# A change to a kernel

A Trainium2 kernel in raw Bass. Each change is traced through the code before it is run; then its result is given, and at the end why.

## The inputs

From the reference program:

~~~python
kernel_name = 'mk_flamingo_gated_d2_seqx_r8_112fb4'
~~~

The reference program's inputs, by name, type and shape:

~~~text
x: float32 [64, 64, 128]
ctx_1024: float32 [64, 64, 128]
g_xattn: float32 [2]
g_ffn: float32 [2]
L0_xattn_wq: float32 [128, 128]
L0_xattn_wk: float32 [128, 128]
L0_xattn_wv: float32 [128, 128]
L0_xattn_wo_w: float32 [128, 128]
L0_xattn_wo_b: float32 [128]
L0_ffn_gate_w: float32 [64, 128]
L0_ffn_gate_bias: float32 [64]
L0_ffn_Wg: float32 [64, 88, 128]
L0_ffn_Wu: float32 [64, 88, 128]
L0_ffn_Wd: float32 [64, 128, 88]
L0_ffn_Sg: float32 [176, 128]
L0_ffn_Su: float32 [176, 128]
L0_ffn_Sd: float32 [128, 176]
L1_xattn_W_q: float32 [128, 128]
L1_xattn_b_q: float32 [128]
L1_xattn_W_k: float32 [128, 128]
L1_xattn_b_k: float32 [128]
L1_xattn_W_v: float32 [128, 128]
L1_xattn_b_v: float32 [128]
L1_xattn_W_o: float32 [128, 128]
L1_xattn_b_o: float32 [128]
L1_ffn_Wg: float32 [128, 8]
L1_ffn_W1: float32 [8, 128, 512]
L1_ffn_b1: float32 [8, 512]
L1_ffn_W2: float32 [8, 512, 128]
L1_ffn_b2: float32 [8, 128]
~~~

## The kernel

This version passes the check below. Parts that the changes do not touch are left out, as marked.

~~~python
import numpy as np
from contextlib import ExitStack
import concourse.bass as bass
from concourse import mybir
ALU = mybir.AluOpType
ACT = mybir.ActivationFunctionType
AX = mybir.AxisListType
F32 = mybir.dt.float32
F32R = mybir.dt.float32r
BF16 = mybir.dt.bfloat16
P = 128
BATCH, SEQ, D = 64, 64, 128
TOK = BATCH * SEQ
HEADS, HD = 16, 8
EPS = 1e-5
MASKED = -1e30
# ... lines 17 to 22 stand in the diff
SHARED = 176
RSCALE = 2.5
ROUTED0 = E0 * I0
ROWS0 = ROUTED0 + SHARED
E1, F1 = 8, 512
# ... lines 28 to 30 left out
C_ID, C_ID2, C_VM, C_JM, C_HM, C_COS, C_SIN, C_BAND, C_TRI, C_END = (
# ... lines 32 to 56 left out
def build(nc, A, out):
    x_dram = A["x"].rearrange("b s d -> (b s) d").rearrange("(t p) d -> p t d", p=P)
    out_dram = out.rearrange("b s d -> (b s) d").rearrange("(t p) d -> p t d", p=P)
    with ExitStack() as ctx:
        def sb(name, shape, dt=F32):
            return ctx.enter_context(nc.sbuf_tensor(name, shape, dt))
        def sem(name):
            return ctx.enter_context(nc.semaphore(name))
        bank = [ctx.enter_context(nc.psum_tensor(f"bank{i}", [P, 512], F32)) for i in range(8)]
        score = bank[0:4]
        w0, w1, w2, w3 = bank[4:8]
        x = sb("x", [P, TOK])
        xn2T = sb("xn2T", [P, TOK])
        rwT = sb("rwT", [P, TOK], F32R)
        cst = sb("cst", [P, C_END])
# ... lines 72 to 79 left out
        mhalf = sb("mhalf", [P, 2])
        idle = sb("idle", [P, 48])
        wq = sb("wq", [P, 2, 2 * P])
        wv = sb("wv", [P, P])
# ... lines 84 to 86 left out
        bcol = sb("bcol", [P, 2])
        bq4 = sb("bq4", [P, 4])
# ... lines 89 to 91 left out
        bvm = sb("bvm", [P, P])
        ctxT = sb("ctxT", [P, 2, GB, 2, SEQ])
        st = sb("st", [P, 2, 2, 6])
        mv = sb("mv", [P, 2, 2, 2])
        ve = sb("ve", [P, 2, 2])
        rs = sb("rs", [P, 2, 2])
        xn = sb("xn", [P, 2, 2, P])
        xnT = sb("xnT", [P, 2, GTOK])
        rope = sb("rope", [P, 4, GTOK])
        qr = sb("qr", [P, GTOK])
        qm = sb("qm", [P, 2, GB, 4, SEQ])
        kr = sb("kr", [P, 2, GTOK])
        vm = sb("vm", [P, 2, GB, STRIPS, VW])
        nmax = sb("nmax", [P, 4, 8], F32R)
        work = sb("work", [P, 4, 512])
        work2 = sb("work2", [P, 3, 512])
        rden = sb("rden", [P, 2, GB, 2])
        rdm = sb("rdm", [P, 2, GB, 2, 2])
        on = sb("on", [P, 2, GB, P])
# ... lines 111 to 119 stand in the diff
        sc = sb("sc", [P, 2 * E0])
        choice = sb("choice", [P, 2 * E0])
# ... lines 122 to 145 left out
            S["ctx"] = [sem(f"ctx_loaded{L}_{i}") for i in range(2)]
# ... lines 147 to 151 left out
        def first(value, n):
            return isinstance(value, int) and value == n
        held = {}
        def hold(eng, semaphore, value):
            eng.wait_ge(semaphore, value)
            if not isinstance(value, int):
                n = held.setdefault((eng.engine, semaphore.name), len(held))
                if eng.engine == mybir.EngineType.Pool:
                    eng.tensor_tensor(idle[:, n:n + 1], mhalf[:, 0:1], mhalf[:, 1:2], ALU.add)
# ... lines 161 to 176 stand in the diff
            S = layers[0]
            def small(L, S):
                pre = f"L{L}_"
                sp.dma_start(gates[:, 0:2], A["g_xattn"].rearrange("(a n) -> a n", a=1).to_broadcast([P, 2])).then_inc(S["weights"], 16)
                sp.dma_start(gates[:, 2:4], A["g_ffn"].rearrange("(a n) -> a n", a=1).to_broadcast([P, 2])).then_inc(S["weights"], 16)
                for n, s in enumerate(("q", "k")):
                    src = A[pre + "w" + s]
                    sp.dma_start(wq[:, n, 0:src.shape[1]], src).then_inc(S["weights"], 16)
                sp.dma_start(wv[:], A[pre + "wv"]).then_inc(S["weights"], 16)
                sp.dma_start(wo[:], A[pre + "wo"]).then_inc(S["weights"], 16)
# ... lines 187 to 217 left out
        def _(pe):
            ident = cst[:, C_ID:C_ID + P]
            def attention(L):
                S = layers[L]
                pe.wait_ge(s_setup, 3)
# ... lines 223 to 243 stand in the diff
                                           start=False, stop=False, skip_group_check=True)
                        mm.then_inc(S["scores"], 1)
                    def shift(u):
                        pe.wait_ge(S["max_done"], M * 4 + (u + 1))
# ... lines 248 to 305 stand in the diff
                            mm = pe.matmul(w[:, h * GTOK:(h + 1) * GTOK], wq[:, n, h * P:(h + 1) * P], rhs,
# ... lines 307 to 382 stand in the diff
                chunks = (46, 32)[L]
                routed = (44, 32)[L]
                pe.wait_ge(s_ffw, (4 * 16, 9 * 16)[L])
                pe.wait_ge(s_sel, 16 * (L + 1))
                pe.wait_ge(S["x2_kept"], GROUPS)
                pe.wait_ge(S["rt_copied"], GROUPS)
                pe.wait_ge(S["x2t_copied"], GROUPS)
                pe.wait_ge(S["o_done"], GROUPS * 4)
                with pe.Fori(0, FGROUPS) as g:
# ... lines 392 to 395 left out
                    def down(c):
                        rows = SHARED // 2 if (L == 0 and c >= routed) else P
# ... lines 398 to 427 left out
                    for t in range(4):
                        mm = pe.transpose(bank[7][:, t * P:(t + 1) * P], ysb[:, t * P:(t + 1) * P], cst[:, C_ID:C_ID + P])
                    mm.then_inc(S["yt"], 1)
# ... lines 431 to 435 left out
        def _(act):
            for L in range(2):
                S = layers[L]
# ... lines 439 to 513 stand in the diff
                with act.Fori(0, FGROUPS) as g:
                    for c in range(chunks):
                        rows = SHARED // 2 if (L == 0 and c >= routed) else P
# ... lines 517 to 519 left out
                        if L == 0:
                            act.activation(work[0:rows, c % 2, :], bank[c % 2][0:rows, :], ACT.Silu).then_inc(S["act"], 1)
                        else:
                            act.activation(work[:, c % 2, :], bank[c % 2][:, :], ACT.Gelu_apprx_tanh,
                                           bias=b1[:, c:c + 1]).then_inc(S["act"], 1)
# ... lines 525 to 527 left out
        def _(dve):
# ... lines 529 to 531 left out
            dve.tensor_copy(band[:], cst[:, C_BAND:C_BAND + 64]).then_inc(s_setup, 1)
            dve.wait_ge(s_x, 64)
            dve.tensor_copy(vm[:, :, :, :, 32:34].rearrange("p a b s c -> p (a b s) c"),
                            cst[:, C_JM:C_JM + 2].unsqueeze(1).to_broadcast([P, 2 * GB * STRIPS, 2])).then_inc(s_ones, 1)
            for L in range(2):
                S = layers[L]
                E = (E0, E1)[L]
                dve.wait_ge(S["tanh"], 1)
                dve.tensor_scalar(gbo[:], brow[:, 0, :], gates[:, L:L + 1], None, ALU.mult)
                if L:
# ... lines 542 to 550 stand in the diff
                        a.then_inc(S["stats"], 1)
                        hold(dve, S["stats"], j + 1)
                        for t in range(2):
                            a = dve.bn_aggr(mv[:, par, t, :], st[:, par, t, :])
                        a.then_inc(S["varp"], 1)
                    def norm_apply():
                        dve.wait_ge(S["rstd"], j * 2 + 2)
                        for t in range(2):
                            a = dve.tensor_scalar(xn[:, par, t, :], x[:, bass.ds(j * GTOK + t * P, P)],
                                                  mv[:, par, t, 0:1], rs[:, par, t:t + 1], ALU.subtract, ALU.mult)
                        a.then_inc(S["xn"], 1)
                    def max_rows(u):
                        dve.wait_ge(S["scores"], M * 4 + (u + 1))
# ... lines 564 to 590 stand in the diff
                                                  cst[:, C_COS + 64 * h:C_COS + 64 * h + 64].unsqueeze(1).to_broadcast([P, GB, 64]),
# ... lines 592 to 600 stand in the diff
                        dve.wait_ge(S["y"], B + 1)
                        dve.wait_ge(S["xb"], B + 1)
                        xs = x[:, bass.ds(B * GTOK, GTOK)]
                        dve.scalar_tensor_tensor(xs, w1[:, 0:GTOK], gates[:, L:L + 1], xb[:, par, :], ALU.mult, ALU.add).then_inc(S["resid"], 1)
                        hold(dve, S["resid"], B + 1)
                        for t in range(2):
                            a = dve.bn_stats(st2[:, t, :], x[:, bass.ds(B * GTOK + t * P, P)])
# ... lines 608 to 638 stand in the diff
                        steps = (10, 5)[L]
                        n = [0]
# ... lines 641 to 664 left out
                        link(dve.scalar_tensor_tensor(wt, wt, (RSCALE, 1.0)[L], wsum[:].unsqueeze(2).to_broadcast([P, 2, E]),
                                                      ALU.mult, ALU.mult))
                        link(dve.tensor_copy(kept, ws))
                        dve.tensor_copy(parts[:, :, 0, :], kept.bitcast(F32).rearrange("p (t e) -> p t e", e=E))
# ... lines 669 to 713 stand in the diff
                dve.wait_ge(S["pt_copied"], GROUPS * 4)
                with dve.Fori(0, FGROUPS) as g:
                    k0 = g * chunks
                    def weigh(c):
# ... lines 718 to 724 left out
                        src = work[:, 2 + c % 2, :] if L == 0 else work[:, c % 2, :]
                        dve.tensor_tensor(work2[:, c % 3, :], src, bank[4 + c % 2][:, :], ALU.mult).then_inc(S["hid"], 1)
                    for c in range(chunks):
                        if L == 0:
                            rows = SHARED // 2 if c >= routed else P
# ... lines 730 to 741 left out
                    dve.scalar_tensor_tensor(xs, bank[7][:, :], gates[:, 2 + L:3 + L], xs, ALU.mult, ALU.add).then_inc(S["x_done"], 1)
                dve.wait_ge(S["x_done"], FGROUPS)
        @block.gpsimd
        def _(pool):
            pool.memset(mhalf[:], -0.5).then_inc(s_half, 1)
            pool.dma_start(sel[:], A["sel0"]).then_inc(s_sel, 16)
            pool.wait_ge(s_half, 1)
            for L in range(2):
                S = layers[L]
# ... lines 751 to 792 stand in the diff
                        vi = val[:, t * 8:t * 8 + 8].unsqueeze(2).to_broadcast([P, 8, 8])
                        gt = cmp[:, 0, t * 64:t * 64 + 64].rearrange("p (i j) -> p i j", j=8)
# ... lines 795 to 806 left out
                def route0(B):
                    n = [0]
                    def link(ins):
                        n[0] += 1
                        ins.then_inc(S["route_p"], 1)
                        hold(pool, S["route_p"], B * 14 + n[0])
                    link(pool.tensor_tensor(gsum[:], gtop[:, :, 0], gtop[:, :, 1], ALU.add))
                    ranks(link, gsum)
                    link(pool.tensor_scalar(rank[:], rank[:], float(TOPG0), None, ALU.is_lt))
                    if not first(B, 0):
                        pool.wait_ge(S["route_v"], B)
                    pool.tensor_tensor(masked[:].rearrange("p (g e) -> p g e", e=8), choice[:].rearrange("p (g e) -> p g e", e=8),
                                       rank[:].unsqueeze(2).to_broadcast([P, 16, 8]), ALU.mult).then_inc(S["p2v"], 1)
                    assert n[0] == 14, n[0]
                def route1(B):
                    n = [0]
                    def link(ins):
                        n[0] += 1
                        ins.then_inc(S["route_p"], 1)
                        hold(pool, S["route_p"], B * 12 + n[0])
                    ranks(link, sg)
                    if not first(B, 0):
                        hold(pool, S["route_v"], B)
                    pool.tensor_scalar(masked[:, 0:16], rank[:], 2.0, None, ALU.is_lt).then_inc(S["p2v"], 1)
                    assert n[0] == 12, n[0]
# ... lines 832 to 835 left out
    I = {k: np.asarray(v) for k, v in inputs.items()}
# ... lines 837 to 867 left out
~~~

## The check

Each version is built for the chip and then run in the instruction-level simulator with its race detector on. The run must end, and the outputs must be finite and agree with the reference within bounds. A version can fail by a data race, a semaphore race, a deadlock, NaN or inf, wrong values, a read of memory that it has not written, or a refusal by the build. The simulator fills memory that was never written with NaN and refuses most reads of bytes that still belong to an earlier tile.

## Change 1, to the kernel above

~~~diff
--- before.py
+++ after.py
@@ -17,6 +17,7 @@
 GB = 4
 GTOK = GB * SEQ
 GROUPS = TOK // GTOK
+LAGS = 8
 STRIPS = 4
 VW = 34
 E0, I0, TOPK0, NG0, TOPG0 = 64, 88, 8, 8, 4
@@ -111,9 +112,9 @@
         aT = sb("aT", [P, GTOK])
         xb = sb("xb", [P, 2, GTOK])
         st2 = sb("st2", [P, 2, 6])
-        mv2 = sb("mv2", [P, 2, 2])
-        ve2 = sb("ve2", [P, 2])
-        rs2 = sb("rs2", [P, 2])
+        mv2 = sb("mv2", [P, 2, 2, 2])
+        ve2 = sb("ve2", [P, 2, 2])
+        rs2 = sb("rs2", [P, 2, 2])
         xn2 = sb("xn2", [P, 2, P])
         ysb = sb("ysb", [P, FTOK])
         sg = sb("sg", [P, 2 * E0])
@@ -161,16 +162,15 @@
                 else:
                     eng.tensor_copy(idle[:, n:n + 1], cst[:, 0:1])
         def slots(eng, step):
-            for j in range(4):
-                step(j, j % 2, True, j >= 1, j >= 2, j >= 3)
-            with eng.Fori(0, (GROUPS - 6) // 2) as i:
+            def has_group(j):
+                return [0 <= j - lag < GROUPS for lag in range(LAGS)]
+            for j in range(LAGS):
+                step(j, j % 2, *has_group(j))
+            with eng.Fori(0, (GROUPS - LAGS) // 2) as i:
                 for h in range(2):
-                    step(i * 2 + 4 + h, h, True, True, True, True)
-            for j in (GROUPS - 2, GROUPS - 1):
-                step(j, j % 2, True, True, True, True)
-            step(GROUPS, 0, False, True, True, True)
-            step(GROUPS + 1, 1, False, False, True, True)
-            step(GROUPS + 2, 0, False, False, False, True)
+                    step(i * 2 + LAGS + h, h, *has_group(LAGS))
+            for j in range(GROUPS, GROUPS + LAGS - 1):
+                step(j, j % 2, *has_group(j))
         @block.sync
         def _(sp):
             sp.dma_start(cst[:], A["cst"]).then_inc(s_const, 16)
@@ -223,21 +223,23 @@
                 pe.wait_ge(S["weights"], N_SMALL[L])
                 if L:
                     pe.wait_ge(layers[0]["x_done"], FGROUPS)
-                def step(j, par, f, m, b, r):
-                    fp, mp = par, 1 - par
-                    M, B, R = j - 1, j - 2, j - 3
+                def step(j, par, n, f, m, v, b, c, r, k):
+                    F, M, V, B, C, K = j - 1, j - 2, j - 3, j - 4, j - 5, j - 7
+                    odd = 1 - par
+                    def peeled(*js):
+                        return isinstance(j, int) and j in js
                     def scores(u):
                         if u == 0:
                             pe.wait_ge(S["k_done"], M + 1)
                             pe.wait_ge(S["q_masked"], M + 1)
-                        if not first(j, 1):
+                        if not first(M, 0):
                             pe.wait_ge(S["probs"], M * 4 + (u - 3))
                         rows = slice(32 * u, 32 * u + 32)
                         for bb in range(GB):
                             for p in range(2):
                                 c = (bb * 2 + p) * SEQ
-                                mm = pe.matmul(score[u][:, c:c + SEQ], qm[rows, mp, bb, 2 * p:2 * p + 2, :],
-                                               kr[rows, mp, bb * SEQ:(bb + 1) * SEQ],
+                                mm = pe.matmul(score[u][:, c:c + SEQ], qm[rows, par, bb, 2 * p:2 * p + 2, :],
+                                               kr[rows, par, bb * SEQ:(bb + 1) * SEQ],
                                                start=(bb == 0 and p == 0), stop=False, skip_group_check=True)
                         if L == 0:
                             mm = pe.matmul(score[u][:, :], idb[:], band[:].unsqueeze(1).to_broadcast([P, 8, 64]),
@@ -248,58 +250,32 @@
                         pe.matmul(score[u][:, :], idr[:], nmax[:, u, :].unsqueeze(2).to_broadcast([P, 8, 64]),
                                   start=False, stop=True, skip_group_check=True).then_inc(S["shifted"], 1)
                     def turn(u):
-                        pe.wait_ge(S["probs"], M * 4 + (u + 1))
-                        w = (w0, w1)[u % 2]
-                        if u == 0:
-                            if f:
-                                pe.wait_ge(S["xt_copied"], j + 1)
-                            else:
-                                pe.wait_ge(S["v_masked"], GROUPS)
-                        if u == 1 and b:
-                            pe.wait_ge(S["resid"], B + 1)
-                        if u == 2:
-                            pe.wait_ge(S["pt_copied"], M * 4 + 1)
-                        if u == 3:
-                            if b:
-                                pe.wait_ge(S["lg_read"], B + 1)
-                            else:
-                                pe.wait_ge(S["pt_copied"], M * 4 + 2)
+                        pe.wait_ge(S["probs"], V * 4 + (u + 1))
+                        w = (w0, w3, w3, w3)[u]
+                        if u == 0 and not (isinstance(j, int) and j - 2 >= GROUPS):
+                            pe.wait_ge(S["k_read"], j - 1)
+                        if u == 1 and k:
+                            pe.wait_ge(S["rt_copied"], K + 1)
                         for bb in range(GB):
                             mm = pe.transpose(w[:, bb * P:(bb + 1) * P], work[:, u, bb * P:(bb + 1) * P], ident)
                         mm.then_inc(S["pt"], 1)
                     def values(u):
-                        pe.wait_ge(S["pt_copied"], M * 4 + (u + 1))
-                        w = (w3, w2)[u % 2]
+                        pe.wait_ge(S["pt_copied"], V * 4 + (u + 1))
+                        w = w2
                         if u == 0:
-                            pe.wait_ge(S["v_done"] if L else S["v_masked"], M + 1)
-                            if r:
-                                pe.wait_ge(S["rt_copied"], R + 1)
-                            elif b:
-                                pe.wait_ge(S["o_done"], M * 4 - 1)
-                            else:
-                                pe.wait_ge(S["k_read"], M + 1)
-                        if u == 1:
-                            if b:
-                                pe.wait_ge(S["x2t_copied"], B + 1)
-                            else:
-                                pe.wait_ge(S["q_read"], j + 1)
-                        if u == 2:
-                            if f:
-                                pe.wait_ge(S["k_read"], j + 1)
-                            else:
-                                pe.wait_ge(S["o_done"], M * 4 + 1)
-                        if u == 3:
-                            pe.wait_ge(S["o_done"], M * 4 + 2)
+                            pe.wait_ge(S["v_done" if L else "v_masked"], V + 1)
+                        if not (u == 0 and first(V, 0)):
+                            pe.wait_ge(S["o_done"], V * 4 + u)
                         for bb in range(GB):
                             mm = pe.matmul(w[:, bb * VW:(bb + 1) * VW], work2[:, u % 2, bb * P:(bb + 1) * P],
-                                           vm[:, mp, bb, u, :], start=True, stop=True)
+                                           vm[:, odd, bb, u, :], start=True, stop=True)
                         mm.then_inc(S["op"], 1)
                     def turn_x():
-                        pe.wait_ge(S["xn"], j + 1)
-                        if not first(j, 0):
-                            pe.wait_ge(S["v_masked"], j)
-                        for t in range(2):
-                            mm = pe.transpose(w0[:, t * P:(t + 1) * P], xn[:, fp, t, :], ident)
+                        pe.wait_ge(S["xn"], F + 1)
+                        if not v and not first(F, 0):
+                            pe.wait_ge(S["k_read"], F)
+                        for t in range(2):
+                            mm = pe.transpose(w0[:, t * P:(t + 1) * P], xn[:, odd, t, :], ident)
                         mm.then_inc(S["xt"], 1)
                     def project(n, w, rhs, done):
                         for h in range(2 - L):
@@ -307,76 +283,82 @@
                                            start=True, stop=True)
                         mm.then_inc(done, 1)
                     def project_q():
-                        if b:
-                            pe.wait_ge(S["at_copied"], B + 1)
-                        elif m:
-                            pe.wait_ge(S["q_read"], j)
-                        pe.wait_ge(S["xt_copied"], j + 1)
-                        project(0, w2, xnT[:, fp, :], S["qp"])
+                        pe.wait_ge(S["xt_copied"], F + 1)
+                        project(0, w0, xnT[:, odd, :], S["qp"])
                     def project_k():
-                        if m:
-                            pe.wait_ge(S["o_done"], M * 4 + 1)
-                        pe.wait_ge(S["ctx"][fp], (j - fp) * 16 + 32)
-                        project(1, w3, ctxT[:, fp, :, 0, :], S["kp"])
+                        pe.wait_ge(S["ctx"][odd], (F - odd) * 16 + 32)
+                        pe.wait_ge(S["q_read"], F + 1)
+                        project(1, w0, ctxT[:, odd, :, 0, :], S["kp"])
                     def project_v():
-                        if m:
-                            pe.wait_ge(S["pt_copied"], M * 4 + 3)
+                        if c:
+                            pe.wait_ge(S["lg_read"], C + 1)
+                        elif b:
+                            pe.wait_ge(S["resid"], B + 1)
+                        elif not first(F, 0):
+                            pe.wait_ge(S["v_masked"], F)
                         for bb in range(GB):
-                            mm = pe.matmul(w0[:, bb * P:(bb + 1) * P], ctxT[:, fp, bb, :, :], wv[:], start=True, stop=True)
+                            mm = pe.matmul(w1[:, bb * P:(bb + 1) * P], ctxT[:, odd, bb, :, :], wv[:], start=True, stop=True)
                         mm.then_inc(S["vp"], 1)
                     def back_attn():
                         pe.wait_ge(S["o_done"], B * 4 + 4)
+                        if peeled(GROUPS + 2, GROUPS + 3):
+                            pe.wait_ge(S["lg_read"], C)
+                        else:
+                            pe.wait_ge(S["v_masked"], j - 1)
                         for bb in range(GB):
-                            mm = pe.matmul(w2[:, bb * SEQ:(bb + 1) * SEQ], on[:, par, bb, :], cst[:, C_ID2:C_ID2 + 64],
+                            mm = pe.matmul(w1[:, bb * SEQ:(bb + 1) * SEQ], on[:, par, bb, :], cst[:, C_ID2:C_ID2 + 64],
                                            start=True, stop=True)
                         mm.then_inc(S["at"], 1)
                     def back_out():
                         pe.wait_ge(S["at_copied"], B + 1)
-                        pe.wait_ge(S["pt_copied"], B * 4 + 4)
                         for t in range(2):
                             mm = pe.matmul(w1[:, t * P:(t + 1) * P], aT[:, t * P:(t + 1) * P], wo[:], start=True, stop=True)
                         mm.then_inc(S["y"], 1)
                     def back_turn():
-                        pe.wait_ge(S["xn2"], B + 1)
-                        if f:
-                            pe.wait_ge(S["q_read"], j + 1)
-                        for t in range(2):
-                            mm = pe.transpose(w2[:, t * P:(t + 1) * P], xn2[:, t, :], ident)
+                        pe.wait_ge(S["xn2"], C + 1)
+                        if b:
+                            pe.wait_ge(S["resid"], B + 1)
+                        else:
+                            pe.wait_ge(S["lg_read"], C)
+                        for t in range(2):
+                            mm = pe.transpose(w1[:, t * P:(t + 1) * P], xn2[:, t, :], ident)
                         mm.then_inc(S["x2t"], 1)
                     def back_logits():
-                        pe.wait_ge(S["x2t_copied"], B + 1)
-                        if m:
-                            pe.wait_ge(S["pt_copied"], M * 4 + 2)
+                        pe.wait_ge(S["x2t_copied"], C + 1)
                         E = (E0, E1)[L]
                         for t in range(2):
                             mm = pe.matmul(w1[:, t * E:(t + 1) * E], ysb[:, t * P:(t + 1) * P], wr[:, 0:E], start=True, stop=True)
                         mm.then_inc(S["lg"], 1)
                     def back_weights():
                         E = (E0, E1)[L]
-                        pe.wait_ge(S["route_v"], R + 1)
-                        if b:
-                            if m:
-                                pe.wait_ge(S["o_done"], M * 4 - 1)
-                            else:
-                                pe.wait_ge(S["o_done"], GROUPS * 4)
+                        pe.wait_ge(S["route_v"], K + 1)
+                        if not v:
+                            pe.wait_ge(S["rt_copied"], K)
                         for t in range(2):
                             mm = pe.transpose(w3[0:2 * E, t * P:(t + 1) * P], rw[:, t * 2 * E:(t + 1) * 2 * E], ident)
                         mm.then_inc(S["rt"], 1)
-                    if m: scores(0); scores(1)
+                    if m: scores(0)
+                    if k: back_weights()
+                    if v: turn(0)
                     if b: back_attn()
+                    if m: scores(1)
+                    if v: values(0); turn(1)
+                    if m: shift(0)
+                    if b: back_out()
                     if f: turn_x()
-                    if m: shift(0); scores(2); shift(1)
-                    if b: back_out()
-                    if r: back_weights()
-                    if m: turn(0); scores(3); shift(2)
+                    if m: scores(2)
+                    if v: values(1); turn(2)
+                    if m: shift(1)
                     if f: project_q()
-                    if m: turn(1); values(0); shift(3)
-                    if b: back_turn()
+                    if c: back_turn()
+                    if m: scores(3)
+                    if v: values(2); turn(3)
+                    if m: shift(2)
                     if f: project_k()
-                    if m: turn(2); values(1)
-                    if b: back_logits()
+                    if c: back_logits()
+                    if v: values(3)
+                    if m: shift(3)
                     if f: project_v()
-                    if m: turn(3); values(2); values(3)
                 slots(pe, step)
             def mixture(L):
                 S = layers[L]
@@ -439,75 +421,81 @@
                 E = (E0, E1)[L]
                 act.wait_ge(S["weights"], N_SMALL[L])
                 act.activation(gates[:], gates[:], ACT.Tanh).then_inc(S["tanh"], 1)
-                def load_ctx(j, par):
-                    src = A["ctxT"][:, bass.ds(j * GTOK, GTOK)].rearrange("d (b s) -> d b s", s=SEQ)
-                    for u in range(2):
-                        act.dma_start(ctxT[:, par, :, u, :], src).then_inc(S["ctx"][par], 16)
                 scale = (HD ** 0.5, HD ** -0.5)[L]
-                def step(j, par, f, m, b, r):
-                    M, B, R = j - 1, j - 2, j - 3
+                def step(j, par, n, f, m, v, b, c, r, k):
+                    F, M, V, B, C, K = j - 1, j - 2, j - 3, j - 4, j - 5, j - 7
+                    odd = 1 - par
+                    def load_context():
+                        if not (first(j, 0) or first(j, 1)):
+                            act.wait_ge(S["vp"], j - 1)
+                        src = A["ctxT"][:, bass.ds(j * GTOK, GTOK)].rearrange("d (b s) -> d b s", s=SEQ)
+                        for u in range(2):
+                            act.dma_start(ctxT[:, par, :, u, :], src).then_inc(S["ctx"][par], 16)
                     def copy_turned(u):
-                        act.wait_ge(S["pt"], M * 4 + (u + 1))
-                        act.activation(work2[:, u % 2, :], (w0, w1)[u % 2][:, :], ACT.Copy).then_inc(S["pt_copied"], 1)
+                        act.wait_ge(S["pt"], V * 4 + (u + 1))
+                        act.activation(work2[:, u % 2, :], (w0, w3, w3, w3)[u][:, :], ACT.Copy).then_inc(S["pt_copied"], 1)
                     def exps(u):
                         act.wait_ge(S["shifted"], M * 4 + (u + 1))
                         act.activation(work[:, u, :], score[u][:, :], ACT.Exp, scale=scale).then_inc(S["probs"], 1)
-                    if first(j, 0):
-                        load_ctx(0, 0)
-                    if f and not first(j, GROUPS - 1):
-                        if not first(j, 0):
-                            act.wait_ge(S["vp"], j)
-                        load_ctx(j + 1, 1 - par)
-                    if b:
+                    def keep_weights():
+                        act.wait_ge(S["rt"], K + 1)
+                        act.activation(rwT[0:2 * E, bass.ds(K * GTOK, GTOK)], w3[0:2 * E, 0:GTOK], ACT.Copy).then_inc(S["rt_copied"], 1)
+                    def copy_attn():
                         act.wait_ge(S["at"], B + 1)
-                        act.activation(aT[:], w2[:, 0:GTOK], ACT.Copy).then_inc(S["at_copied"], 1)
-                    if f:
-                        act.wait_ge(S["xt"], j + 1)
-                        act.activation(xnT[:, par, :], w0[:, 0:GTOK], ACT.Copy).then_inc(S["xt_copied"], 1)
-                    if m:
-                        exps(0)
-                        exps(1)
-                    if r:
-                        act.wait_ge(S["rt"], R + 1)
-                        act.activation(rwT[0:2 * E, bass.ds(R * GTOK, GTOK)], w3[0:2 * E, 0:GTOK], ACT.Copy).then_inc(S["rt_copied"], 1)
-                    if m:
-                        copy_turned(0)
-                        exps(2)
-                    if m:
-                        copy_turned(1)
-                        exps(3)
-                    if f and L == 1:
-                        act.wait_ge(S["qp"], j + 1)
-                        if first(j, 0):
-                            act.wait_ge(S["prep"], 1)
+                        act.activation(aT[:], w1[:, 0:GTOK], ACT.Copy).then_inc(S["at_copied"], 1)
+                    def copy_xn():
+                        act.wait_ge(S["xt"], F + 1)
+                        act.activation(xnT[:, odd, :], w0[:, 0:GTOK], ACT.Copy).then_inc(S["xt_copied"], 1)
+                    def copy_xn2():
+                        if isinstance(C, int) and C > 0:
+                            act.wait_ge(S["x2_kept"], C)
+                        act.wait_ge(S["x2t"], C + 1)
+                        act.activation(ysb[:, 0:GTOK], w1[:, 0:GTOK], ACT.Copy).then_inc(S["x2t_copied"], 1)
+                    def mask_queries():
+                        if L == 0:
+                            act.wait_ge(S["q_roped"], F + 1)
+                        else:
+                            act.wait_ge(S["qp"], F + 1)
+                            if first(F, 0):
+                                act.wait_ge(S["prep"], 1)
                         for h in range(4):
-                            a = act.activation(qm[:, par, :, h, :], w2[:, 0:GTOK].rearrange("p (b s) -> p b s", s=SEQ), ACT.Identity,
-                                               bias=bq4[:, h:h + 1], scale=cst[:, C_HM + h:C_HM + h + 1])
+                            if L == 0:
+                                a = act.activation(qm[:, odd, :, h, :], qr[:].rearrange("p (b s) -> p b s", s=SEQ), ACT.Copy,
+                                                   scale=cst[:, C_HM + h:C_HM + h + 1])
+                            else:
+                                a = act.activation(qm[:, odd, :, h, :], w0[:, 0:GTOK].rearrange("p (b s) -> p b s", s=SEQ), ACT.Identity,
+                                                   bias=bq4[:, h:h + 1], scale=cst[:, C_HM + h:C_HM + h + 1])
                         a.then_inc(S["q_masked"], 1)
-                    if b:
-                        act.wait_ge(S["x2t"], B + 1)
-                        act.activation(ysb[:, 0:GTOK], w2[:, 0:GTOK], ACT.Copy).then_inc(S["x2t_copied"], 1)
-                    if f and L == 0:
-                        act.wait_ge(S["q_roped"], j + 1)
-                        for h in range(4):
-                            a = act.activation(qm[:, par, :, h, :], qr[:].rearrange("p (b s) -> p b s", s=SEQ), ACT.Copy,
-                                               scale=cst[:, C_HM + h:C_HM + h + 1])
-                        a.then_inc(S["q_masked"], 1)
-                    if m:
-                        copy_turned(2)
-                    if b:
-                        act.wait_ge(S["lg"], B + 1)
+                    def read_logits():
+                        if L == 1 and not first(C, 0):
+                            act.wait_ge(S["p2v"], C)
+                        act.wait_ge(S["lg"], C + 1)
                         if L == 0:
                             act.activation(sg[:], w1[:, 0:2 * E0], ACT.Exp, scale=-1.0).then_inc(S["lg_read"], 1)
                         else:
                             act.activation(sg[:, 0:2 * E1], w1[:, 0:2 * E1], ACT.Copy).then_inc(S["lg_read"], 1)
-                        act.wait_ge(S["x2t_copied"], B + 1)
-                        act.activation(xn2T[:, bass.ds(B * GTOK, GTOK)], ysb[:, 0:GTOK], ACT.Copy).then_inc(S["x2_kept"], 1)
-                        if L == 1:
-                            act.wait_ge(S["v2a"], B + 1)
-                            act.activation(sc[:, 0:2 * E1], choice[:, 0:2 * E1], ACT.Exp).then_inc(S["a2v"], 1)
-                    if m:
-                        copy_turned(3)
+                    def keep_xn2():
+                        act.wait_ge(S["x2t_copied"], C + 1)
+                        act.activation(xn2T[:, bass.ds(C * GTOK, GTOK)], ysb[:, 0:GTOK], ACT.Copy).then_inc(S["x2_kept"], 1)
+                    if n: load_context()
+                    if k: keep_weights()
+                    if v: copy_turned(0)
+                    if b: copy_attn()
+                    if v: copy_turned(1)
+                    if m: exps(0)
+                    if f: copy_xn()
+                    if v: copy_turned(2)
+                    if m: exps(1)
+                    if f and L == 1: mask_queries()
+                    if c: copy_xn2()
+                    if v: copy_turned(3)
+                    if m: exps(2)
+                    if c: read_logits(); keep_xn2()
+                    if f and L == 0: mask_queries()
+                    if m: exps(3)
+                    if c and L == 1:
+                        act.wait_ge(S["v2a"], C + 1)
+                        act.activation(sc[:, 0:2 * E1], choice[:, 0:2 * E1], ACT.Exp).then_inc(S["a2v"], 1)
                 slots(act, step)
                 chunks = (46, 32)[L]
                 routed = (44, 32)[L]
@@ -542,9 +530,9 @@
                     dve.tensor_tensor(bvm[:].rearrange("p (s c) -> p s c", c=32), brow[:, 1, :].rearrange("p (s c) -> p s c", c=32),
                                       cst[:, C_VM:C_VM + 32].unsqueeze(1).to_broadcast([P, 4, 32]), ALU.mult)
                 dve.tensor_scalar(bq4[:], cst[:, C_HM:C_HM + 4], bcol[:, 0:1] if L else 0.0, None, ALU.mult).then_inc(S["prep"], 1)
-                def step(j, par, f, m, b, r):
-                    M, B, R = j - 1, j - 2, j - 3
-                    mp = 1 - par
+                def step(j, par, n, f, m, v, b, c, r, k):
+                    F, M, V, B, C, R = j - 1, j - 2, j - 3, j - 4, j - 5, j - 6
+                    odd = 1 - par
                     def norm_stats():
                         for t in range(2):
                             a = dve.bn_stats(st[:, par, t, :], x[:, bass.ds(j * GTOK + t * P, P)])
@@ -564,27 +552,27 @@
                         dve.tensor_reduce(nmax[:, u, :], score[u][:].rearrange("p (a k) -> p a k", k=SEQ), AX.X, ALU.max,
                                           negate=True).then_inc(S["max_done"], 1)
                     def outs(u):
-                        w = (w3, w2)[u % 2]
-                        dve.wait_ge(S["op"], M * 4 + (u + 1))
+                        w = w2
+                        dve.wait_ge(S["op"], V * 4 + (u + 1))
                         o = w[:, 0:GB * VW].rearrange("p (b c) -> p b c", c=VW)
-                        dve.reciprocal(rden[:, mp, :, :], o[:, :, 32:34]).then_inc(S["rden"], 1)
-                        dve.wait_ge(S["rden"], M * 4 + (u + 1))
-                        dve.tensor_tensor(rdm[:, mp, :, :, :], rden[:, mp, :, :].unsqueeze(3).to_broadcast([P, GB, 2, 2]),
+                        dve.reciprocal(rden[:, odd, :, :], o[:, :, 32:34]).then_inc(S["rden"], 1)
+                        dve.wait_ge(S["rden"], V * 4 + (u + 1))
+                        dve.tensor_tensor(rdm[:, odd, :, :, :], rden[:, odd, :, :].unsqueeze(3).to_broadcast([P, GB, 2, 2]),
                                           cst[:, C_JM:C_JM + 2].unsqueeze(1).unsqueeze(1).to_broadcast([P, GB, 2, 2]),
                                           ALU.mult).then_inc(S["rdm"], 1)
-                        dve.wait_ge(S["rdm"], M * 4 + (u + 1))
-                        dve.tensor_tensor(on[:, mp, :, 32 * u:32 * u + 32].rearrange("p b (h d) -> p b h d", d=HD),
+                        dve.wait_ge(S["rdm"], V * 4 + (u + 1))
+                        dve.tensor_tensor(on[:, odd, :, 32 * u:32 * u + 32].rearrange("p b (h d) -> p b h d", d=HD),
                                           o[:, :, 0:32].rearrange("p b (h d) -> p b h d", d=HD),
-                                          rdm[:, mp, :, :, :].rearrange("p b q r -> p b (q r)").unsqueeze(3).to_broadcast([P, GB, 4, HD]),
+                                          rdm[:, odd, :, :, :].rearrange("p b q r -> p b (q r)").unsqueeze(3).to_broadcast([P, GB, 4, HD]),
                                           ALU.mult).then_inc(S["o_done"], 1)
                     def rotate(n, w, ready, read):
-                        dve.wait_ge(ready, j + 1)
+                        dve.wait_ge(ready, F + 1)
                         if n == 0:
-                            if not first(j, 0):
-                                dve.wait_ge(S["q_roped"], j)
+                            if not first(F, 0):
+                                dve.wait_ge(S["q_roped"], F)
                         else:
-                            if not first(j, 0):
-                                dve.wait_ge(S["k_done"], j)
+                            if not first(F, 0):
+                                dve.wait_ge(S["k_done"], F)
                         for h in range(2):
                             a = dve.tensor_tensor(rope[:, 2 * n + h, :].rearrange("p (b s) -> p b s", s=SEQ),
                                                   w[:, h * GTOK:(h + 1) * GTOK].rearrange("p (b s) -> p b s", s=SEQ),
@@ -592,9 +580,9 @@
                                                   ALU.mult)
                         a.then_inc(read, 1)
                     def mask_values():
-                        dve.wait_ge(S["vp"], j + 1)
-                        dve.tensor_tensor(vm[:, par, :, :, 0:32],
-                                          w0[:].rearrange("p (b s c) -> p b s c", b=GB, c=32),
+                        dve.wait_ge(S["vp"], F + 1)
+                        dve.tensor_tensor(vm[:, odd, :, :, 0:32],
+                                          w1[:].rearrange("p (b s c) -> p b s c", b=GB, c=32),
                                           cst[:, C_VM:C_VM + 32].unsqueeze(1).unsqueeze(1).to_broadcast([P, GB, 4, 32]),
                                           ALU.mult).then_inc(S["v_masked"], 1)
                     def residual():
@@ -608,31 +596,31 @@
                         a.then_inc(S["stats2"], 1)
                         hold(dve, S["stats2"], B + 1)
                         for t in range(2):
-                            a = dve.bn_aggr(mv2[:, t, :], st2[:, t, :])
+                            a = dve.bn_aggr(mv2[:, par, t, :], st2[:, t, :])
                         a.then_inc(S["varp2"], 1)
                     def norm2_apply():
-                        dve.wait_ge(S["rstd2"], B * 2 + 2)
-                        for t in range(2):
-                            a = dve.tensor_scalar(xn2[:, t, :], x[:, bass.ds(B * GTOK + t * P, P)],
-                                                  mv2[:, t, 0:1], rs2[:, t:t + 1], ALU.subtract, ALU.mult)
+                        dve.wait_ge(S["rstd2"], C * 2 + 2)
+                        for t in range(2):
+                            a = dve.tensor_scalar(xn2[:, t, :], x[:, bass.ds(C * GTOK + t * P, P)],
+                                                  mv2[:, odd, t, 0:1], rs2[:, odd, t:t + 1], ALU.subtract, ALU.mult)
                         a.then_inc(S["xn2"], 1)
                     def route_scores():
-                        dve.wait_ge(S["lg_read"], B + 1)
+                        dve.wait_ge(S["lg_read"], C + 1)
                         dve.tensor_scalar(sc[:], sg[:], 1.0, None, ALU.add).then_inc(S["v2a"], 1)
-                        dve.wait_ge(S["v2a"], B * 3 + 1)
+                        dve.wait_ge(S["v2a"], C * 3 + 1)
                         dve.reciprocal(sc[:], sc[:]).then_inc(S["v2a"], 1)
-                        dve.wait_ge(S["v2a"], B * 3 + 2)
+                        dve.wait_ge(S["v2a"], C * 3 + 2)
                         dve.tensor_tensor(choice[:].rearrange("p (t e) -> p t e", e=E0), sc[:].rearrange("p (t e) -> p t e", e=E0),
                                           brow[:, 1, 0:E0].unsqueeze(1).to_broadcast([P, 2, E0]), ALU.add).then_inc(S["v2a"], 1)
-                        hold(dve, S["v2a"], B * 3 + 3)
+                        hold(dve, S["v2a"], C * 3 + 3)
                         for g in range(16):
                             a = dve.max(gtop[:, g, :], choice[:, g * 8:(g + 1) * 8])
                         a.then_inc(S["v2p"], 1)
                     def route_logits():
                         lg = sg[:, 0:2 * E1].rearrange("p (t e) -> p t e", e=E1)
-                        dve.wait_ge(S["lg_read"], B + 1)
+                        dve.wait_ge(S["lg_read"], C + 1)
                         dve.tensor_reduce(top8[:, 0, 0:2], lg, AX.X, ALU.max).then_inc(S["v2p"], 1)
-                        dve.wait_ge(S["v2p"], B + 1)
+                        dve.wait_ge(S["v2p"], C + 1)
                         dve.tensor_tensor(choice[:, 0:2 * E1].rearrange("p (t e) -> p t e", e=E1), lg,
                                           top8[:, 0, 0:2].unsqueeze(2).to_broadcast([P, 2, E1]), ALU.subtract).then_inc(S["v2a"], 1)
                     def route_weights():
@@ -669,45 +657,28 @@
                         dve.tensor_tensor(parts[:, :, 1, :], wt, kept.bitcast(F32).rearrange("p (t e) -> p t e", e=E),
                                           ALU.subtract).then_inc(S["route_v"], 1)
                         assert n[0] == steps, n[0]
-                    if f:
-                        norm_stats()
-                    if m:
-                        max_rows(0)
-                        max_rows(1)
-                    if f:
-                        norm_apply()
-                    if m:
-                        max_rows(2)
-                    if b:
-                        residual()
-                    if r:
-                        route_weights()
-                    if m:
-                        max_rows(3)
-                    if f and L == 0:
-                        rotate(0, w2, S["qp"], S["q_read"])
-                    if b:
-                        norm2_apply()
-                    if m:
-                        outs(0)
-                    if f:
-                        if L == 0:
-                            rotate(1, w3, S["kp"], S["k_read"])
-                        else:
-                            dve.wait_ge(S["kp"], j + 1)
-                            dve.tensor_scalar(kr[:, par, :], w3[:, 0:GTOK], bcol[:, 1:2], None, ALU.add).then_inc(S["k_done"], 1)
-                    if m:
-                        outs(1)
-                    if f:
-                        mask_values()
-                    if b:
-                        if L == 0:
-                            route_scores()
-                        else:
-                            route_logits()
-                    if m:
-                        outs(2)
-                        outs(3)
+                    def bias_keys():
+                        dve.wait_ge(S["kp"], F + 1)
+                        dve.tensor_scalar(kr[:, odd, :], w0[:, 0:GTOK], bcol[:, 1:2], None, ALU.add).then_inc(S["k_done"], 1)
+                    if c: norm2_apply()
+                    if m: max_rows(0)
+                    if n: norm_stats()
+                    if m: max_rows(1)
+                    if v: outs(0)
+                    if b: residual()
+                    if m: max_rows(2)
+                    if v: outs(1)
+                    if f and L == 0: rotate(0, w0, S["qp"], S["q_read"])
+                    if m: max_rows(3)
+                    if v: outs(2)
+                    if f and L == 0: rotate(1, w0, S["kp"], S["k_read"])
+                    if f and L == 1: bias_keys()
+                    if v: outs(3)
+                    if f: mask_values()
+                    if n: norm_apply()
+                    if r: route_weights()
+                    if c and L == 0: route_scores()
+                    if c and L == 1: route_logits()
                 slots(dve, step)
                 chunks = (46, 32)[L]
                 routed = (44, 32)[L]
@@ -751,42 +722,44 @@
                 pool.wait_ge(S["prep"], 1)
                 if L:
                     pool.dma_start(sel1, A["sel1"]).then_inc(s_sel, 16)
-                def step(j, par, f, m, b, r):
-                    M, B, R = j - 1, j - 2, j - 3
-                    if b:
-                        if not first(B, 0):
-                            pool.wait_ge(S["resid"], B)
-                        pool.tensor_tensor(xb[:, par, :].rearrange("p (t d) -> p t d", d=P),
-                                           x[:, bass.ds(B * GTOK, GTOK)].rearrange("p (t d) -> p t d", d=P),
+                def step(j, par, n, f, m, v, b, c, r, k):
+                    F, V, B, R = j - 1, j - 3, j - 4, j - 6
+                    odd = 1 - par
+                    def add_bias():
+                        if not (first(V, 0) or first(V, 1)):
+                            pool.wait_ge(S["resid"], V - 1)
+                        pool.tensor_tensor(xb[:, odd, :].rearrange("p (t d) -> p t d", d=P),
+                                           x[:, bass.ds(V * GTOK, GTOK)].rearrange("p (t d) -> p t d", d=P),
                                            gbo[:].unsqueeze(1).to_broadcast([P, 2, P]), ALU.add).then_inc(S["xb"], 1)
-                    if f:
-                        hold(pool, S["varp"], j + 1)
-                        pool.tensor_scalar(ve[:, par, :], mv[:, par, :, 1], EPS, None, ALU.add).then_inc(S["rstd"], 1)
-                        pool.wait_ge(S["rstd"], j * 2 + 1)
-                        pool.tensor_tensor(rs[:, par, :], ve[:, par, :], mhalf[:], ALU.pow).then_inc(S["rstd"], 1)
-                    if b:
-                        hold(pool, S["varp2"], B + 1)
-                        pool.tensor_scalar(ve2[:], mv2[:, :, 1], EPS, None, ALU.add).then_inc(S["rstd2"], 1)
-                        pool.wait_ge(S["rstd2"], B * 2 + 1)
-                        pool.tensor_tensor(rs2[:], ve2[:], mhalf[:], ALU.pow).then_inc(S["rstd2"], 1)
-                    if f and L == 0:
-                        pool.wait_ge(S["q_read"], j + 1)
-                        if not first(j, 0):
-                            pool.wait_ge(S["q_masked"], j)
+                    def deviation(varp, rstd, group, var, plus, inverse):
+                        hold(pool, varp, group + 1)
+                        pool.tensor_scalar(plus, var, EPS, None, ALU.add).then_inc(rstd, 1)
+                        pool.wait_ge(rstd, group * 2 + 1)
+                        pool.tensor_tensor(inverse, plus, mhalf[:], ALU.pow).then_inc(rstd, 1)
+                    def rope_queries():
+                        pool.wait_ge(S["q_read"], F + 1)
+                        if not first(F, 0):
+                            pool.wait_ge(S["q_masked"], F)
                         pool.tensor_tensor(qr[:], rope[:, 0, :], rope[:, 1, :], ALU.add).then_inc(S["q_roped"], 1)
-                        pool.wait_ge(S["k_read"], j + 1)
-                        pool.tensor_tensor(kr[:, par, :], rope[:, 2, :], rope[:, 3, :], ALU.add).then_inc(S["k_done"], 1)
-                    if f and L == 1:
-                        pool.wait_ge(S["v_masked"], j + 1)
-                        v = vm[:, par, :, :, 0:32]
-                        pool.tensor_tensor(v, v, bvm[:].rearrange("p (s c) -> p s c", c=32).unsqueeze(1).to_broadcast([P, GB, 4, 32]),
+                    def rope_keys():
+                        pool.wait_ge(S["k_read"], F + 1)
+                        pool.tensor_tensor(kr[:, odd, :], rope[:, 2, :], rope[:, 3, :], ALU.add).then_inc(S["k_done"], 1)
+                    def bias_values():
+                        pool.wait_ge(S["v_masked"], F + 1)
+                        vals = vm[:, odd, :, :, 0:32]
+                        pool.tensor_tensor(vals, vals, bvm[:].rearrange("p (s c) -> p s c", c=32).unsqueeze(1).to_broadcast([P, GB, 4, 32]),
                                            ALU.add).then_inc(S["v_done"], 1)
-                    if b and L == 0:
-                        pool.wait_ge(S["v2p"], B + 1)
-                        route0(B)
-                    if b and L == 1:
-                        pool.wait_ge(S["lg_read"], B + 1)
-                        route1(B)
+                    if r and L == 0:
+                        pool.wait_ge(S["v2p"], R + 1)
+                        route0(R)
+                    if r and L == 1:
+                        pool.wait_ge(S["lg_read"], R + 1)
+                        route1(R)
+                    if b: deviation(S["varp2"], S["rstd2"], B, mv2[:, par, :, 1], ve2[:, par, :], rs2[:, par, :])
+                    if f and L == 0: rope_queries(); rope_keys()
+                    if n: deviation(S["varp"], S["rstd"], j, mv[:, par, :, 1], ve[:, par, :], rs[:, par, :])
+                    if v: add_bias()
+                    if f and L == 1: bias_values()
                 def ranks(link, val):
                     for t in range(2):
                         vj = val[:, t * 8:t * 8 + 8].unsqueeze(1).to_broadcast([P, 8, 8])
~~~

### Trace

1. The hunks in order.
 - Constants: `LAGS = 8`.
 - Buffers: `mv2`, `ve2`, `rs2` gain a parity dimension, 32 bytes in all.
 - `slots`: eight flags per step; peeled j=0..7, a loop of (16-8)/2=4 trips, peeled j=16..22.
 - PE: groups F=j-1, M=j-2, V=j-3, B=j-4, C=j-5, K=j-7. w0 now takes `turn(0)`, `turn_x`, q and k; w1 takes v, attn, out, turn, logits; w2 takes all `values`; w3 takes `turn(1..3)` and `back_weights`. Waits and issue order are rewritten.
 - ACT: steps become functions, reordered; `load_context` loads group j; new waits on `x2_kept` and `p2v`.
 - DVE: new lags and order, R=j-6; bank names follow.
 - Pool: new order; `add_bias` at V, `deviation` shared, routing at R.

2. Flags and trips. `has_group` gives [0 <= j-lag < 16] for lags 0..7, eight values for n,f,m,v,b,c,r,k. In the loop `has_group(8)` is all true: groups 8..1. The loop covers j=8..15, with K=1..8. At j=22 only k holds, K=15. All 16 groups pass every stage. Parities: F, V, C and K have the opposite parity to j, so `odd`; M, B and R use `par`. These match `ctxT[:, odd]`, `kr[rows, par]`, `vm[:, odd]`, `on[:, par]` and `mv2[:, odd]` at C. The indices agree.

3. Bank w0. `turn(0)` waits `k_read >= j-1`: group j-2, projected in slot j-1, has been read. At j=3 that is 2; at j=17 it is 16. At j=18 the wait goes, but f is false at 17, and `values(0)` of slot 17 waited for the copy of its `turn(0)`. `turn_x` follows `values(0)`, which waited `pt_copied` V*4+1; with v false, j=2 waits `k_read >= 1`. `project_q` waits `xt_copied`, `project_k` waits `q_read`. In layer 1 the printed `bias_keys` increments `k_done`, not `k_read`; the passing code also waits on `k_read` and `q_read` there, and the semaphore table that would settle the names is left out and unchanged.

4. Bank w1. `back_attn` waits `v_masked >= j-1`: j=4 gives 3 (groups 0..2) and j=17 gives 16. At j=18 and 19 it waits `lg_read` 13 and 14, the logits of the slot before. `back_out` waits `at_copied`. `back_turn` waits `resid` B+1, or at j=20 `lg_read` 15. `back_logits` waits `x2t_copied`. `project_v` waits `lg_read` C+1; at j=4 `resid`; at j=2,3 `v_masked` F. Every successive owner of w1 follows the previous reader, as the bank-collision rule of the Trainium skill's PSUM page requires.

5. Banks w2 and w3. `values(u)` waits `o_done >= V*4+u`, so each fill follows the previous read; only V=0, u=0 skips it. On w3, `turn(2)` follows `values(1)`, which waited the copy of `turn(1)`; `turn(3)` follows `values(2)`; the next slot follows `values(3)`. `turn(1)` waits `rt_copied` K+1 after `back_weights`. With v false, j=19..22, `back_weights` waits `rt_copied` K. No overlap is left.

6. Does `exps(u)` for M overwrite `work[:, u]` while `turn(u)` still reads V? It waits `shifted`; PE issues `turn(0), turn(1), shift(0)`, then `turn(2), shift(1)`, `turn(3), shift(2)`, and `shift(3)` last. Matmuls complete in program order (the Trainium skill, TensorE), so `shift(u)` proves `turn(u)` finished. Likewise `work2[u % 2]`: `pt` of `turn(2)` follows `values(0)`. The reuse closes.

7. Other reuse.
 - `vm[:, odd]`: `mask_values` for F follows `outs(3)` of V, whose `op` count reaches V*4+4.
 - `xn[:, par]`: `norm_apply` follows `mask_values`, past PE's older `turn_x`.
 - `ctxT[:, par]`: `vp >= j-1` means group j-2 is finished. The count (F-odd)*16+32 gives 32, 32, 64, 64.
 - `xb[:, odd]`: `resid >= V-1` frees group V-2.
 - `mv2` and `rs2`: aggregation two slots later follows `norm2_apply`, which waited `rstd2`.
 - `sg` in layer 1: `p2v >= C` covers Pool's ranks of C-1, and ACT waited `v2a` for DVE's read. In layer 0, `lg` depends on `xn2` of C, issued after the previous `route_scores`.
 - `choice`: `route_scores` sits behind `route_weights(R)`.

8. Deadlock. In a middle slot: PE scores(0), DVE max(0), PE `shift(0)`, ACT `exps(0)`, `copy_xn`, PE `project_q`, DVE `rotate(0)`, PE `project_k`. `values(1)` needs `outs(0)`, which needs only scores(1) and `values(0)`, both earlier. `back_turn` needs `residual`, behind `outs(0)` and `back_out`. `values(2)` needs `outs(1)`, behind `max_rows(2)`, scores already issued. `project_v` needs `read_logits`, behind `exps(2)` and `shift(2)`. Pool's `deviation` for j follows `rope_keys`, fed by `rotate(1)`, which precedes `norm_apply` on DVE. `xb` of B and `rstd2` of C come from the previous slot. No cycle appears.

9. Is `rw` safe between `route_weights(R)` on DVE and `back_weights(K)`, K=R-1, on PE in the same slot? Through j=18 DVE has passed `outs(3)`, whose `op` follows `back_weights`; at j=19 `residual` waits `y`, also after it. At j=20 and 21 the printed DVE calls before it carry no same-slot PE dependence: only `norm2_apply` at 20, nothing at 21. PE waits `route_v` 14 or 15 and transposes; DVE must first go through the routing chain. The body of `route_weights` before `parts` is written is partly left out and unchanged; whether it waits on `rt` cannot be read. This is the one hazard the printed lines do not close, and they do not establish a failure.

10. Names. `c` is local in `scores`; `project_v` reads the flag `c`. Pool renames its view `vals`, since `v` is a flag. `n` inside `route_weights` is local. No clash, and the new operands keep their engines and legal memories: ACT and DVE alone read PSUM.

11. Weighing. Bank ownership, counts and slot order close throughout. The riskiest printed access, `exps(u)` into `work`, closes by `shift(u)` issued after `turn(u)`. The residual doubt is `rw` in the last two routing slots, a possible data race depending on an unprinted wait. The forecast is a pass, with a race as the alternative.

Verdict before the run: it passes the check (chance of passing: 66 in 100).

### Result

The version passed the check.

## Why change 1 passed

A near version failed with a data race:

~~~text
RaceCondition: Single-core race (core 0)
WRITE(sg) without proper synchronization with prior op READ(sg) which is Pool instruction #513, but this WRITE is only synchronized with Pool instructions through #511.
Prior Instruction I-8620 :  PL TensorTensor wait:S[lg_read1]>=1 out=[dt.float32@cmp_set:[[256, 128], [1, 64]]] in=[dt.float32@sg_set:[[128, 128], [0, 8], [1, 8]], dt.float32@sg_set:[[128, 128], [1, 8], [0, 8]]] op=AluOpType.subtract  update:S[route_p1]++1
Current Instruction I-4421 : ACT Activation wait:S[lg1]>=2 out=[dt.float32@sg_set:[[128, 128], [1, 16]]] in=[dt.float32@bank5_set:[[512, 128], [1, 16]], 0, 1, 0] func=ActivationFunctionType.Copy  update:S[lg_read1]++1
~~~

From that version to this one:

~~~diff
--- before.py
+++ after.py
@@ -468,4 +468,6 @@
                         a.then_inc(S["q_masked"], 1)
                     def read_logits():
+                        if L == 1 and not first(C, 0):
+                            act.wait_ge(S["p2v"], C)
                         act.wait_ge(S["lg"], C + 1)
                         if L == 0:
~~~

The rule, from the message and the code: ACT may overwrite `sg` only after Pool's last read of it is ordered before. In layer 1 `read_logits` writes group C = j-5, while Pool's `route1` ranks group R = j-6 in the same slot.

`act.wait_ge(S["p2v"], C)` keeps it right. `route1` increments `p2v` once per group, on the `masked` instruction issued after `hold(pool, S["route_p"], B * 12 + n[0])` has counted all 12 links, so `p2v >= C` means the ranks of groups 0 to C-1 are finished.

The near version differs only by lacking these two lines. Its message names a Pool subtract reading `sg`, waiting `lg_read1>=1`, and an ACT Copy writing `sg`, waiting `lg1>=2`: group 0's ranks against group 1's logits, slot j=6. Pool #513 read; the write was synchronized only through #511.

Before the change Pool computed `rstd2` for group B after `route1` of group B-1, and `norm2_apply` waited for that `rstd2`, so the new logits came after the old ranks. Now Pool computes `rstd2` for group C one slot before `route1` ranks group C-1, so that order is gone. The wait cannot stall: Pool's group C-1 needs only `lg_read` and `route_v` from earlier slots.

The trace in hindsight. The forecast was right. Step 7 decided it: "`p2v >= C` covers Pool's ranks of C-1". Step 9 is false in "the one hazard the printed lines do not close": `gtop` and `choice`, read by Pool's `route0` and rewritten by `route_scores`, also rest on left-out lines of `route_weights` at j=16 to 20, where `norm_apply` and its same-slot `rstd` wait no longer run, and step 3 leaves layer 1's `k_read` and `q_read` to an unprinted table. Step 7's line on `choice` rests on the same left-out lines in those slots. Step 11 repeats the error of step 9 in "The residual doubt is `rw`". Step 8 does not run the new `p2v` wait; it closes, since Pool routes C-1 first in its slot. The pass settles the `rw`, `choice` and layer 1 semaphore doubts for the simulator; the chip was not run.

To carry over. When a software pipeline moves one engine's stage a slot later, check each single-buffered tile it reads for the next group's writer, and find the wait that counts that reader's finish, separately for each layer's path.
